# A change to a kernel

A Trainium2 kernel in raw Bass. Each change is traced through the code before it is run; then its result is given, and at the end why.

## The inputs

From the reference program:

~~~python
kernel_name = 'mk_adaln_d2_jaxref_r8_ab4df4'
~~~

The reference program's inputs, by name, type and shape:

~~~text
L0_attn_x: float32 [4, 1024, 128]
L0_attn_Wi: float32 [512, 128]
L0_attn_conv_w: float32 [256, 1, 4]
L0_attn_conv_b: float32 [256]
L0_attn_Wx: float32 [96, 256]
L0_attn_Wdt: float32 [256, 64]
L0_attn_bdt: float32 [256]
L0_attn_A_log: float32 [256, 16]
L0_attn_Dp: float32 [256]
L0_attn_Wo: float32 [128, 256]
L0_ffn_router_w: float32 [8, 128]
L0_ffn_w_gate: float32 [8, 256, 128]
L0_ffn_w_up: float32 [8, 256, 128]
L0_ffn_w_down: float32 [8, 128, 256]
L0_c: float32 [4, 128]
L0_wmod: float32 [128, 768]
L1_attn_W_in: float32 [128, 772]
L1_attn_conv_w: float32 [512, 4]
L1_attn_conv_b: float32 [512]
L1_attn_dt_bias: float32 [4]
L1_attn_A_log: float32 [4]
L1_attn_D: float32 [4]
L1_attn_rms_w: float32 [256]
L1_attn_W_out: float32 [256, 128]
L1_attn_ln_g: float32 [128]
L1_attn_ln_b: float32 [128]
L1_ffn_gate_w: float32 [8, 128]
L1_ffn_gate_b: float32 [8]
L1_ffn_expert_bias: float32 [8]
L1_ffn_w1: float32 [8, 128, 512]
L1_ffn_b1: float32 [8, 512]
L1_ffn_w2: float32 [8, 512, 128]
L1_ffn_b2: float32 [8, 128]
L1_c: float32 [4, 128]
L1_wmod: float32 [128, 768]
~~~

## The kernel

This version passes the check below. Parts that the changes do not touch are left out, as marked.

~~~python
from contextlib import ExitStack
import concourse.bass as bass
from concourse import mybir
ALU = mybir.AluOpType
ACT = mybir.ActivationFunctionType
F32 = mybir.dt.float32
BF16 = mybir.dt.bfloat16
AX = mybir.AxisListType.X
P = 128
NBATCH = 4
SEQ = 1024
TOKENS = NBATCH * SEQ
TILES = TOKENS // P
BT = SEQ // P
COL = 512
# ... lines 16 to 22 left out
RANK = 64
F0 = 256
NE = 8
D_STATE = 128
HEADS = 4
HD = D_IN // HEADS
F1 = 512
# ... lines 30 to 41 stand in the diff
            "dtl_done last_done oc_done fin sq_done tail_step h_step norm_done added conv_step conv_read")
def setup(nc, a, m):
    with ExitStack() as ctx:
        sb = lambda name, shape, dt=F32: ctx.enter_context(nc.sbuf_tensor("su_" + name, shape, dt))
        sem = lambda name: m.kept.enter_context(nc.semaphore("su_" + name))
        ps = ctx.enter_context(nc.psum_tensor("ps_setup", [P, 8, COL], F32))
# ... lines 48 to 59 left out
        gsign = sb("gsign", [P, 2, 2, NBATCH, P])
        gate_raw = sb("gate_raw", [P, 2, 2, NBATCH, P])
        small, big, s_silu, s_modT, s_modB, s_v, s_exp = (
# ... lines 63 to 69 stand in the diff
        lng = sb("lng", [P, P])
        lnb = sb("lnb", [P, P])
        s_early, s_counted = sem("s_early"), sem("s_counted")
        norm = make_norm(nc, ctx, m, 0, 0, [ps[:, 3, :], ps[:, 5, :]])
        block = ctx.enter_context(nc.Block())
        n_small, n_big, n_early = [0], [0], [0]
        @block.sync
        def _(sp):
            def load(dst, src, s=small, n=n_small):
                sp.dma_start(dst, src).then_inc(s, 16)
                n[0] += 1
            sp.dma_start(m.X[:], a["L0_attn_x"].rearrange("b (j p) d -> p (b j) d", p=P)).then_inc(s_x, 16)
            for l, name in ((0, "L0"), (1, "L1")):
                load(cT[:, l, :], a[name + "_cT"], s_early, n_early)
                load(wmod[:, l, :], a[name + "_wmod"], s_early, n_early)
            load(m.ident[:], a["ident"], s_early, n_early)
# ... lines 86 to 91 stand in the diff
            load(m.wz0[:], a["L0_WiT"][:, D_IN:2 * D_IN])
            load(m.tap1[:], a["tap1"])
            load(m.win1[:], a["L1_attn_W_in"][:, D_IN:D_IN + COL])
# ... lines 95 to 115 left out
            load(m.gb1[:, 1, :], a["L1_ffn_expert_bias"].partition_broadcast(P))
            load(m.router[:], a["router_T"], big, n_big)
            load(m.gate1[:], a["gate_T"], big, n_big)
# ... lines 119 to 132 stand in the diff
            act.activation(scT[:], cT[:], ACT.Silu).then_inc(s_silu, 1)
            for b in range(NBATCH):
                norm.root(act, b)
            act.wait_ge(small, 16 * n_small[0])
            act.activation(m.negA0[:], alog0[:], ACT.Exp).then_inc(s_exp, 1)
            act.activation(m.negA1[:], alog1[:], ACT.Exp).then_inc(s_exp, 1)
            act.wait_ge(s_modB, 16)
            for l in range(2):
                for g in range(2):
                    src = ps[:, GATE_BANK[l][g], 0:NBATCH * P].rearrange("p (b d) -> p b d", b=NBATCH)
                    act.activation(gate_raw[:, l, g], src, ACT.Abs).then_inc(s_abs, 1)
            act.wait_ge(s_bank_read, 1)
            for b in range(NBATCH):
                norm.write(act, b)
        @block.tensor
        def _(pe):
            pe.wait_ge(s_silu, 1)
            for l in range(2):
                for j in range(6):
                    mm = pe.matmul(ps[:, 1, (6 * l + j) * NBATCH:(6 * l + j + 1) * NBATCH],
                                   wmod[:, l, j * P:(j + 1) * P], scT[:, l, :], start=True, stop=True)
            mm.then_inc(s_modT, 1)
# ... lines 155 to 172 left out
        def _(dve):
            steps = [0]
            def step(ins):
                steps[0] += 1
                ins.then_inc(s_v, 1)
# ... lines 178 to 180 left out
            dve.wait_ge(s_counted, TILES)
# ... lines 182 to 229 left out
class Norm:
    GROUP = 4
    def moments(self, dve, b):
        T = slice(b * BT, (b + 1) * BT)
        mean, var, tmp = self.mean[:, T], self.var[:, T], self.tmp[:, T]
        stats, chain, before = self.m.stats[:, T], self.chain, 7 * b
# ... lines 236 to 238 left out
        dve.tensor_tensor(var, stats[:, :, 2], stats[:, :, 5], ALU.add).then_inc(chain, 1)
        dve.wait_ge(chain, before + 3)
        dve.tensor_scalar(mean, mean, 0.5, None, ALU.mult).then_inc(chain, 1)
        dve.scalar_tensor_tensor(tmp, tmp, 0.25, tmp, ALU.mult, ALU.mult).then_inc(chain, 1)
        dve.wait_ge(chain, before + 5)
        dve.scalar_tensor_tensor(var, var, 1.0 / P, tmp, ALU.mult, ALU.add).then_inc(chain, 1)
        dve.wait_ge(chain, before + 6)
        dve.tensor_scalar(var, var, EPS, None, ALU.add).then_inc(chain, 1)
    def root(self, act, b):
        T = slice(b * BT, (b + 1) * BT)
        act.wait_ge(self.chain, 7 * b + 7)
        act.activation(self.rstd[:, T], self.var[:, T], ACT.Sqrt).then_inc(self.root_done, 1)
    def normalize(self, dve, b):
        T = slice(b * BT, (b + 1) * BT)
        dve.wait_ge(self.root_done, b + 1)
        dve.reciprocal(self.rstd[:, T], self.rstd[:, T]).then_inc(self.inverted, 1)
# ... lines 255 to 258 left out
    def turn(self, pe, b):
        for g in range(2 * b, 2 * b + 2):
            pe.wait_ge(self.xn_done, (g + 1) * self.GROUP)
            if g >= 2:
                pe.wait_ge(self.written, g - 1)
            for j in range(self.GROUP):
                tr = pe.transpose(self.banks[g % 2][:, j * P:(j + 1) * P], self.xn[:, g * self.GROUP + j, :],
                                  self.m.ident[:])
            tr.then_inc(self.turned, 1)
    def write(self, act, b):
        scale = self.m.scale[:, self.layer, self.sub, b:b + 1]
        shift = self.m.shift[:, self.layer, self.sub, b:b + 1]
        for r in range(2):
            act.wait_ge(self.turned, 2 * b + r + 1)
            act.activation(self.m.hT[:, b, PAD + r * COL:PAD + (r + 1) * COL], self.banks[r], ACT.Identity,
                           bias=shift, scale=scale).then_inc(self.written, 1)
def make_norm(nc, ctx, m, layer, sub, banks):
    norm = Norm()
    sb = lambda name, shape: ctx.enter_context(nc.sbuf_tensor(f"n{layer}{sub}_" + name, shape, F32))
    norm.m, norm.layer, norm.sub, norm.banks = m, layer, sub, banks
    norm.mean, norm.var, norm.rstd, norm.tmp = (sb(n, [P, TILES]) for n in ("mean", "var", "rstd", "tmp"))
    norm.xn = m.rows if (layer, sub) in ROW_NORMS else sb("xn", [P, TILES, P])
    norm.chain, norm.root_done, norm.inverted, norm.xn_done, norm.turned, norm.written = (
        m.kept.enter_context(nc.semaphore(f"n{layer}{sub}_" + n))
        for n in ("chain", "root_done", "inverted", "xn_done", "turned", "written"))
    return norm
def norm_for_experts(nc, a, m, layer):
    with ExitStack() as ctx:
        banks = [ctx.enter_context(nc.psum_tensor(f"n{layer}1_ps{i}", [P, COL], F32))[:] for i in range(2)]
        norm = make_norm(nc, ctx, m, layer, 1, banks)
        modulated = m.kept.enter_context(nc.semaphore(f"n{layer}1_modulated"))
# ... lines 290 to 302 stand in the diff
                norm.moments(dve, b)
            for b in range(NBATCH):
                norm.normalize(dve, b)
        @block.tensor
        def _(pe):
            def logits(b):
                pe.wait_ge(norm.written, 2 * b + 2)
                for t in range(b * BT, (b + 1) * BT):
                    c0 = PAD + t % BT * P
                    pe.matmul(m.logits[:, t * NE:(t + 1) * NE], m.hT[:, b, c0:c0 + P],
                              (m.router, m.gate1)[layer][:], start=True, stop=True)
            for b in range(NBATCH):
                norm.turn(pe, b)
                if b > 0:
                    logits(b - 1)
            logits(NBATCH - 1)
        @block.scalar
        def _(act):
            for b in range(NBATCH):
                norm.root(act, b)
            for b in range(NBATCH):
                norm.write(act, b)
        @block.gpsimd
        def _(pool):
            modulate(pool, m, layer, 1, modulated, norm.turned)
def modulate(pool, m, layer, sub, done, turned=None):
    n = ROW_NORMS.index((layer, sub))
    for b in range(NBATCH):
        if turned:
            pool.wait_ge(turned, 2 * b + 2)
        rows = m.rows[:, b * BT:(b + 1) * BT, :]
# ... lines 334 to 337 left out
def mamba(nc, m):
    UNITS = 2 * N0
    TOTAL = NBATCH * UNITS
    BCS, BUS, HS, DS = 3, 4, 5, 3
# ... lines 342 to 356 left out
    with ExitStack() as ctx:
        sb = lambda name, shape, dt=F32: ctx.enter_context(nc.sbuf_tensor("ma_" + name, shape, dt))
        sem = lambda name: m.kept.enter_context(nc.semaphore("ma_" + name))
        y_ps = [ctx.enter_context(nc.psum_tensor(f"y_ps{i}", [P, SEQ], F32)) for i in range(HALVES)]
        decay = [ctx.enter_context(nc.psum_tensor(f"decay_ps{i}", [P, COL], F32)) for i in range(DS)]
        piece = ctx.enter_context(nc.psum_tensor("piece_ps", [P, COL], F32))
# ... lines 363 to 371 left out
        rows = [nc.dram_tensor(f"bc_rows{b}", (2 * N0, SEQ), F32).ap() for b in range(NBATCH)]
# ... lines 373 to 377 left out
        loaded = [sem(f"loaded{i}") for i in range(BCS)]
        block = ctx.enter_context(nc.Block())
        col = lambda c: slice(c * COL, (c + 1) * COL)
        @block.sync
        def _(sp):
            def store(b):
                sp.wait_ge(piece_read, read_low(b, NCOL - 1))
                sp.dma_start(rows[b], low[RANK:RANK + 2 * N0, :]).then_inc(stored, 16)
            store(0)
            for q in range(NBATCH * N0):
                b, n = q // N0, q % N0
                if n == 12 and b + 1 < NBATCH:
                    store(b + 1)
                if n == 0:
                    sp.wait_ge(stored, 16 * (b + 1))
                if q >= BCS:
                    g = 2 * (q - BCS) + 1
                    sp.wait_ge(product_done, vector_products[g + 1])
                    if pool_products[g + 1]:
                        sp.wait_ge(pool_product_done, pool_products[g + 1])
                sp.dma_start(bc[q % BCS][:], rows[b][2 * n:2 * n + 2, :].partition_broadcast(P)
                             ).then_inc(loaded[q % BCS], 16)
# ... lines 400 to 614 left out
        def _(dve):
# ... lines 616 to 647 left out
            def add_out(b, q):
                dve.wait_ge(out_done, 2 * b + q + 1)
                xs = m.X[:, b * BT + 4 * q:b * BT + 4 * q + 4, :]
                dve.tensor_tensor(xs, xs, piece[:].rearrange("p (t d) -> p t d", t=4), ALU.add).then_inc(x_done, 1)
            def count(b):
# ... lines 653 to 685 left out
def route(nc, a, m, layer):
    choices = CHOICES[layer]
    slots = SLOTS[layer]
    tag = f"r{layer}_"
    with ExitStack() as ctx:
        sb = lambda name, shape, dt=F32: ctx.enter_context(nc.sbuf_tensor(tag + name, shape, dt))
        sem = lambda name: m.kept.enter_context(nc.semaphore(tag + name))
        ahead_ps = ctx.enter_context(nc.psum_tensor(tag + "ahead_ps", [P, TILES * NE], F32))
        total_ps = ctx.enter_context(nc.psum_tensor(tag + "total_ps", [P, TILES * NE], F32))
        R = [P, TILES, NE]
# ... lines 696 to 698 left out
        mx = [sb(f"mx{k}", [P, TILES]) for k in range(choices)]
        first = sb("first", [P, TILES])
        past = sb("past", [P, NE, TILES])
# ... lines 702 to 709 stand in the diff
        @block.tensor
        def _(pe):
            pe.wait_ge(chosen_done, 1)
# ... lines 713 to 718 stand in the diff
                for k in range(choices):
                    act.wait_ge(near_done, k + 1)
                    act.activation(ex[:], val[:], ACT.Exp).then_inc(exp_done, 1)
        @block.vector
        def _(dve):
            steps = [0]
            def then(ins):
                steps[0] += 1
                ins.then_inc(step, 1)
                dve.wait_ge(step, steps[0])
# ... lines 729 to 735 left out
            if layer == 1:
                then(dve.tensor_tensor(lg[:], lgv, m.gb1[:, 0, :].unsqueeze(1).broadcast_to(R), ALU.add))
                first_of_max(lg, onehot[0], mx[0])
                dve.tensor_copy(chosen[:], onehot[0][:]).then_inc(chosen_done, 1)
            else:
# ... lines 741 to 744 left out
                dve.tensor_tensor(chosen[:], onehot[0][:], onehot[1][:], ALU.add).then_inc(chosen_done, 1)
            dve.wait_ge(counted, 1)
            total = total_ps[:].rearrange("p (t e) -> p t e", t=TILES)
            for e in range(NE):
                ins = dve.tensor_tensor_scan(upto[:, :, e], m.ones[:, 0:TILES], total[:, :, e], 0.0, ALU.mult, ALU.add)
# ... lines 750 to 757 left out
            then(dve.tensor_tensor(place[:], place[:], ahead_ps[:].rearrange("p (t e) -> p t e", t=TILES), ALU.add))
            then(dve.tensor_tensor(place[:], place[:], start[:].unsqueeze(1).broadcast_to(R), ALU.add))
# ... lines 760 to 766 stand in the diff
            then(dve.tensor_reduce(owner[:], past_tile[:], AX, ALU.add))
            then(dve.tensor_scalar(owner[:], owner[:], float(NE - 1), None, ALU.min))
            then(dve.tensor_copy(m.owner[:, 0:slots], owner[:]))
            if layer == 0:
                for k in range(choices):
# ... lines 772 to 777 left out
                    dve.tensor_scalar(val[:], val[:], -1.0, 0.0, ALU.mult, ALU.min).then_inc(near_done, 1)
                    dve.wait_ge(exp_done, k + 1)
# ... lines 780 to 970 stand in the diff
    GROUPS = TILES // GROUP
    tag = f"c{layer}_"
    with ExitStack() as ctx:
        sb = lambda name, shape, dt=F32: ctx.enter_context(nc.sbuf_tensor(tag + name, shape, dt))
        sem = lambda name: m.kept.enter_context(nc.semaphore(tag + name))
        BUFFERS = 3
        y = [[sb(f"y{i}_{k}", [P, GROUP, P]) for k in range(choices)] for i in range(BUFFERS)]
        fetched = [sem(f"fetched{i}") for i in range(BUFFERS)]
        summed, x_done, stored, counted = sem("summed"), sem("x_done"), sem("stored"), sem("counted")
# ... lines 980 to 982 left out
        block = ctx.enter_context(nc.Block())
        @block.tensor
        def _(pe):
            if layer == 0:
                for b in range(NBATCH):
                    norm.turn(pe, b)
        @block.scalar
        def _(act):
            if layer == 0:
                for b in range(NBATCH):
                    norm.root(act, b)
                    norm.write(act, b)
        @block.gpsimd
        def _(pool):
            for g in range(GROUPS):
                if g >= BUFFERS:
                    pool.wait_ge(x_done, g - BUFFERS + 1)
                for k in range(choices):
                    for t in range(GROUP):
                        pool.indirect_dma_start(y[g % BUFFERS][k][:, t, :], None, m.ys[layer], bass.IndirectOffsetOnAxis(
                            ap=m.where[:, k, g * GROUP + t:g * GROUP + t + 1], axis=0)).then_inc(fetched[g % BUFFERS], 16)
        @block.vector
        def _(dve):
            n = [0]
            def then(ins):
                n[0] += 1
                ins.then_inc(summed, 1)
                dve.wait_ge(summed, n[0])
            for g in range(GROUPS):
                dve.wait_ge(fetched[g % BUFFERS], 16 * GROUP * choices * (g // BUFFERS + 1))
                ys = y[g % BUFFERS]
                tiles = slice(g * GROUP, (g + 1) * GROUP)
# ... lines 1015 to 1031 left out
        def _(sp):
            if layer == 1:
                for g in range(GROUPS):
                    sp.wait_ge(x_done, g + 1)
                    sp.dma_start(m.out[g // 2, g % 2 * COL:(g % 2 + 1) * COL, :].rearrange("(t p) d -> p t d", p=P),
                                 m.X[:, g * GROUP:(g + 1) * GROUP, :]).then_inc(stored, 16)
                sp.wait_ge(stored, 16 * GROUPS)
def ssd(nc, m):
    with ExitStack() as ctx:
        sb = lambda name, shape, dt=F32: ctx.enter_context(nc.sbuf_tensor("ss_" + name, shape, dt))
        two = lambda name, shape: [sb(f"{name}{i}", shape) for i in range(2)]
        sem = lambda name: m.sems["ss_" + name]
# ... lines 1044 to 1046 left out
        NB = COL // P
# ... lines 1048 to 1055 left out
        outs = sb("outs", [P, TILES, P + 1])
# ... lines 1057 to 1061 left out
        last, lastx = sb("last", [P, HEADS]), sb("lastx", [P, HEADS])
        gm, bt = two("gm", [P, P]), two("bt", [P, P])
        xdt, xdd, S = (two(n, [P, HEADS, HD]) for n in ("xdt", "xdd", "S"))
# ... lines 1065 to 1072 left out
        modulated = m.kept.enter_context(nc.semaphore("ss_modulated"))
        block = ctx.enter_context(nc.Block())
# ... lines 1075 to 1086 left out
        tiles = lambda b, t: ONE + b * BT + t
# ... lines 1088 to 1301 left out
        def _(pool):
            modulate(pool, m, 1, 0, modulated)
            for b in range(NBATCH):
                x = m.X[:, b * BT:(b + 1) * BT, :]
                pool.tensor_tensor(x, x, m.lnb_gate[:, b, :].unsqueeze(1).broadcast_to([P, BT, P]), ALU.add
                                   ).then_inc(added, 1)
            with pool.Fori(0, NBATCH) as b:
                for t in range(BT):
                    if t > 0:
                        pool.wait_ge(cdec_done, states(b, t) + 1)
                        pool.wait_ge(y_done, freed(b, t))
                        pool.tensor_tensor(cts[t % 2][:], cdec[t % 2][:], four(xbc[3][:, tok(t)]), ALU.mult
                                           ).then_inc(cts_done, 1)
                    pool.wait_ge(gm_done, tiles(b, t) + 1)
                    pool.wait_ge(dec_done, tiles(b, t) + 1)
                    pool.wait_ge(y_done, freed(b, t))
                    pool.tensor_tensor(mm_sb[t % 2][:], dec[t % 2][:], four(gm[t % 2][:]), ALU.mult
                                       ).then_inc(m_done, 1)
        @block.vector
        def _(dve):
# ... lines 1322 to 1405 left out
            def then(ins):
                chain[0] += 1
                ins.then_inc(tail_step, 1)
                dve.wait_ge(tail_step, ONE + chain[0])
# ... lines 1410 to 1416 left out
            with dve.Fori(0, NBATCH) as b:
                here = bass.ds(b * BT, BT)
                os, rs, ss_b, stats_b = outs[:, here, 0:P], m.rows[:, here, :], ss[:, here], stats[:, here, :]
                for i in range(BT):
                    one = slice(i, i + 1)
                    dve.scalar_tensor_tensor(os[:, one, :], os[:, one, :], ss_b[:, one], rs[:, one, :],
                                             ALU.mult, ALU.add).then_inc(h_step, 1)
# ... lines 1424 to 1427 left out
            dve.wait_ge(h_step, ONE + 2 * TILES)
# ... lines 1429 to 1440 left out
            with dve.Fori(0, NBATCH) as b:
# ... lines 1442 to 1447 left out
                dve.wait_ge(h_step, ONE + 2 * TILES + b * 2 + 1)
                dve.sem_inc(m.passed, 1)
                xs, stats_b = m.X[:, here, :], m.stats[:, here, :]
                dve.tensor_tensor(xs, xs, o, ALU.add).then_inc(h_step, 1)
                dve.wait_ge(h_step, ONE + 2 * TILES + b * 2 + 2)
# ... lines 1453 to 1455 left out
def build(nc, a, out):
    with ExitStack() as ctx:
        sb = lambda name, shape, dt=F32: ctx.enter_context(nc.sbuf_tensor(name, shape, dt))
        m = Memory()
        m.X = sb("X", [P, TILES, P])
        m.stats = sb("stats", [P, TILES, 6])
        m.hT = sb("hT", [P, NBATCH, PAD + SEQ])
        m.ident = sb("ident", [P, P])
# ... lines 1464 to 1473 stand in the diff
        m.shift_row = sb("shift_row", [P, len(ROW_NORMS), NBATCH, P])
        m.shift = sb("shift", [P, 2, 2, NBATCH])
        m.scale = sb("scale", [P, 2, 2, NBATCH])
        m.gate = sb("gate", [P, 2, 2, NBATCH, P])
# ... lines 1478 to 1485 left out
        m.d1 = sb("d1", [P, HALVES])
        m.wout1 = sb("wout1", [P, HALVES, P])
        m.lng_gate = sb("lng_gate", [P, NBATCH, P])
# ... lines 1489 to 1501 stand in the diff
        m.wz0 = sb0("wz0", [P, D_IN])
        m.cb0 = sb0("cb0", [P, HALVES])
        m.wx = sb0("wx", [P, HALVES, RANK + 2 * N0])
# ... lines 1505 to 1510 left out
        m.sems = {}
        for tag, names in (("ss_", SSD_SEMS), ("so_", SORTED_SEMS)):
            for name in names.split():
# ... lines 1514 to 1533 stand in the diff
            if layer == 0:
                layer0.close()
def kernel(**inputs):
    import numpy as np
    import concourse.bacc as bacc
    from concourse.bass_utils import run_bass_kernel_spmd
# ... lines 1540 to 1546 stand in the diff
    arrays = {
        "L0_cT": laid("L0_c", T), "L1_cT": laid("L1_c", T), "L0_wmod": laid("L0_wmod"), "L1_wmod": laid("L1_wmod"),
        "L0_attn_x": laid("L0_attn_x"), "L0_WiT": laid("L0_attn_Wi", T),
# ... lines 1550 to 1572 stand in the diff
        aps[name] = nc.dram_tensor("in_" + name, v.shape, mybir.dt.from_np(v.dtype), kind="ExternalInput").ap()
    out = nc.dram_tensor("out", (NBATCH, SEQ, P), F32, kind="ExternalOutput").ap()
    build(nc, aps, out)
    r = run_bass_kernel_spmd(nc, [{"in_" + k: v for k, v in arrays.items()}], core_ids=[0])
    return r.results[0]["out"]
~~~

## The check

Each version is built for the chip and then run in the instruction-level simulator with its race detector on. The run must end, and the outputs must be finite and agree with the reference within bounds. A version can fail by a data race, a semaphore race, a deadlock, NaN or inf, wrong values, a read of memory that it has not written, or a refusal by the build. The simulator fills memory that was never written with NaN and refuses most reads of bytes that still belong to an earlier tile. The race detector takes semaphore waits and drains, with what follows from them, as order. Queue order serves between TensorE's matmuls and transposes, except in the row-tile case below; on another engine it does not order a compute instruction's write after an earlier compute instruction's read, whatever the distance. It also counts as data races, when nothing orders them, two engines on one PSUM bank and 32-partition quadrant, reads included; two matmuls from different row tiles of one tiling mode into one bank and quadrant; and two Pool instructions in which different Q7 cores both read or both write the same 16 partitions, the cores being counted from each operand's start partition. A wait on an engine's compute instruction covers its earlier compute instructions. Most reads of SBUF or PSUM bytes last written under another tensor's name are refused, padding included.

## Change 1, to the kernel above

~~~diff
--- before.py
+++ after.py
@@ -30,12 +30,13 @@
 CHOICES = (2, 1)
 SLOTS = tuple(c * TILES + NE for c in CHOICES)
 ROW_NORMS = ((0, 1), (1, 0), (1, 1))
-LATE = (48, 80)
+WIDTH = (3 * F0, 2 * F1 + F1 // P + P)
+LATE = (16, 48)
 class Memory:
     pass
 ONE = 1
-SORTED_SEMS = ("xt_done xt_read up_done act_done wide_done ht_done ht_read out_done out_read "
-               "loaded0 loaded1 stored0 stored1")
+SORTED_SEMS = ("copied turned turn_read up_done act_done ht_done out_done out_read fetched0 fetched1 fetched2 "
+               "fetched3 fetched4 fetched5 fetched6 fetched7 stored0 stored1")
 SSD_SEMS = ("proj_done proj_read dt_done dt_step dt_ready dtt_done dtt_read dA_done cs_done tr_done "
             "csc_done seg_done dec_done cdec_done lastx_done gm_done m_done cts_done xdt_done xdd_done "
             "bt_done y_done st_done s_done s_step yd_done yg_done yq_done o_done "
@@ -63,7 +64,6 @@
             sem(n) for n in ("small", "big", "s_silu", "s_modT", "s_modB", "s_v", "s_exp"))
         s_abs = sem("s_abs")
         s_bank_read = sem("s_bank_read")
-        s_zeros = sem("s_zeros")
         s_x = sem("s_x")
         GATE_BANK = ((0, 2), (4, 6))
         ROW_BANK = ((3, 5), (7, 1), (0, 2))
@@ -86,6 +86,7 @@
             load(m.tri[:], a["tri"])
             load(m.before[:], a["before"])
             load(m.count[:], a["count"].partition_broadcast(P))
+            load(m.ids[:], a["ids"])
             load(cw0[:], a["L0_conv_row"].partition_broadcast(P))
             load(cw1[:], a["L1_conv_row"][:, 0:D_IN].partition_broadcast(P))
             load(win0[:], a["L0_WiT"][:, 0:D_IN])
@@ -119,14 +120,7 @@
             for name, semaphore in m.sems.items():
                 if not name.startswith("so_"):
                     sp.sem_inc(semaphore, ONE)
-            sp.wait_ge(s_zeros, 1)
-            for layer in range(2):
-                sp.dma_start(m.xs[layer].rearrange("(p q) d -> p q d", p=P),
-                             m.zeros[:].unsqueeze(1).broadcast_to([P, SLOTS[layer], P])).then_inc(m.cleared, 16)
             sp.wait_ge(big, 16 * n_big[0])
-        @block.gpsimd
-        def _(pool):
-            pool.memset(m.zeros[:], 0.0).then_inc(s_zeros, 1)
         @block.scalar
         def _(act):
             act.wait_ge(s_early, 16 * n_early[0])
@@ -290,13 +284,16 @@
         block = ctx.enter_context(nc.Block())
         @block.sync
         def _(sp):
+            w = m.w[layer]
             if layer == 0:
-                sp.dma_start(m.wgu[:, :, 0:F0], a["w_gate_T"].rearrange("e k f -> k e f")).then_inc(m.late, 16)
-                sp.dma_start(m.wgu[:, :, F0:2 * F0], a["w_up_T"].rearrange("e k f -> k e f")).then_inc(m.late, 16)
-                sp.dma_start(m.wdown[:], a["w_down_T"].rearrange("e (j p) d -> p e j d", p=P)).then_inc(m.late, 16)
+                sp.dma_start(w[:], a["experts0"]).then_inc(m.late, 16)
             else:
-                sp.dma_start(m.w1[:], a["L1_ffn_w1"].rearrange("e k f -> k e f")).then_inc(m.late, 16)
-                sp.dma_start(m.w2[:], a["L1_ffn_w2"].rearrange("e (j p) d -> p e j d", p=P)).then_inc(m.late, 16)
+                sp.dma_start(w[:, :, 0:WIDTH[1] - P], a["experts1"]).then_inc(m.late, 16)
+                sp.dma_start(w[:, :, WIDTH[1] - P:], a["L1_ffn_b2"].partition_broadcast(P)).then_inc(m.late, 16)
+            for b in range(NBATCH):
+                sp.wait_ge(modulated, 2 * b + 2)
+                sp.dma_start(m.xs[layer][b * SEQ:(b + 1) * SEQ, :].rearrange("(t p) d -> p t d", p=P),
+                             m.rows[:, b * BT:(b + 1) * BT, :]).then_inc(m.rows_stored, 16)
         @block.vector
         def _(dve):
             for b in range(NBATCH):
@@ -702,8 +699,14 @@
         used, upto_e, start = (sb(n, [P, NE]) for n in ("used", "upto_e", "start"))
         past_tile = sb("past_tile", [1, slots, NE])
         owner = sb("owner", [1, slots])
-        step, near_done, exp_done, chosen_done, counted, placed, sent, loaded = (
-            sem(n) for n in "step near_done exp_done chosen_done counted placed sent loaded".split())
+        take_ps = ctx.enter_context(nc.psum_tensor(tag + "take_ps", [P, slots], F32))
+        parts = sb("parts", [P, 2, choices, TILES], mybir.dt.uint32)
+        slot = sb("slot", [P, choices, TILES])
+        spot = sb("spot", [P, choices, TILES])
+        at_spot = sb("at_spot", [P, choices, TILES, P])
+        in_slot = sb("in_slot", [P, choices, TILES, slots])
+        step, near_done, exp_done, chosen_done, counted, marked, taken = (
+            sem(n) for n in "step near_done exp_done chosen_done counted marked taken".split())
         block = ctx.enter_context(nc.Block())
         over = lambda t: t[:].unsqueeze(2).broadcast_to(R)
         numbers = m.count[:, 0:NE].unsqueeze(1).broadcast_to(R)
@@ -713,6 +716,12 @@
             flat = chosen[:].rearrange("p t e -> p (t e)")
             pe.matmul(ahead_ps[:], m.before[:], flat, start=True, stop=True)
             pe.matmul(total_ps[:], m.ones[:], flat, start=True, stop=True).then_inc(counted, 1)
+            for k in range(choices):
+                for t in range(TILES):
+                    pe.wait_ge(marked, 2 * (k * TILES + t) + 2)
+                    mm = pe.matmul(take_ps[:], at_spot[:, k, t, :], in_slot[:, k, t, :], start=(k + t == 0),
+                                   stop=(k == choices - 1 and t == TILES - 1))
+            mm.then_inc(taken, 1)
         @block.scalar
         def _(act):
             if layer == 0:
@@ -760,7 +769,18 @@
             for k in range(choices):
                 then(dve.tensor_tensor(val[:], onehot[k][:], place[:], ALU.mult))
                 then(dve.tensor_reduce(first[:], val[:], AX, ALU.add))
-                dve.tensor_copy(m.where[:, k, :], first[:]).then_inc(placed, 1)
+                then(dve.tensor_copy(m.where[:, k, :], first[:]))
+            where = m.where[:, 0:choices, :]
+            then(dve.tensor_scalar(parts[:, 0], where, 7, None, ALU.logical_shift_right))
+            then(dve.tensor_scalar(parts[:, 1], where, P - 1, None, ALU.bitwise_and))
+            then(dve.tensor_copy(slot[:], parts[:, 0]))
+            then(dve.tensor_copy(spot[:], parts[:, 1]))
+            for k in range(choices):
+                for t in range(TILES):
+                    dve.tensor_scalar(at_spot[:, k, t, :], m.count[:], spot[:, k, t:t + 1], None, ALU.is_equal
+                                      ).then_inc(marked, 1)
+                    dve.tensor_scalar(in_slot[:, k, t, :], m.count[:, 0:slots], slot[:, k, t:t + 1], m.ids[:, t:t + 1],
+                                      ALU.is_equal, ALU.mult).then_inc(marked, 1)
             S = [1, slots, NE]
             then(dve.tensor_tensor(past_tile[:], m.count[0:1, 0:slots].unsqueeze(2).broadcast_to(S),
                                    upto_e[0:1, :].unsqueeze(1).broadcast_to(S), ALU.is_ge))
@@ -780,191 +800,145 @@
                     then(dve.tensor_tensor(ex[:], ex[:], keep[:], ALU.mult))
                     then(dve.tensor_reduce(first[:], ex[:], AX, ALU.add))
                     then(dve.reciprocal(m.weight[:, k, :], first[:]))
-        @block.gpsimd
-        def _(pool):
-            pool.wait_ge(m.cleared, 32)
-            for k in range(choices):
-                pool.wait_ge(placed, k + 1)
-                for t in range(TILES):
-                    pool.indirect_dma_start(m.xs[layer], bass.IndirectOffsetOnAxis(ap=m.where[:, k, t:t + 1], axis=0),
-                                            m.rows[:, t, :], None).then_inc(sent, 16)
-            pool.wait_ge(sent, 16 * choices * TILES)
+            dve.wait_ge(taken, 1)
+            then(dve.tensor_copy(m.take[:, 0:slots], take_ps[:]))
         @block.sync
         def _(sp):
-            if layer == 0:
-                sp.wait_ge(m.late, LATE[0])
-            else:
-                sp.dma_start(m.b1[:], a["L1_ffn_b1"].partition_broadcast(P)).then_inc(loaded, 16)
-                sp.dma_start(m.b2[:], a["L1_ffn_b2"].partition_broadcast(P)).then_inc(loaded, 16)
-                sp.wait_ge(loaded, 32)
-                sp.wait_ge(m.late, LATE[1])
+            sp.wait_ge(m.late, LATE[layer])
 def sorted_experts(nc, m, layer):
     slots = SLOTS[layer]
     FB = (F0 if layer == 0 else F1) // P
-    FW = FB * P
-    GROUP = 4
-    BODY = 2 * GROUP
-    turns = slots // BODY
+    UP = 2 * F0 if layer == 0 else F1
+    width = WIDTH[layer]
+    GROUP, READ = 4, 8
+    ROWS, WS, HS = 8, 4, 3
     tag = f"s{layer}_"
     with ExitStack() as ctx:
         sb = lambda name, shape, dt=F32: ctx.enter_context(nc.sbuf_tensor(tag + name, shape, dt))
+        sem = lambda name: m.sems["so_" + name]
+        base = layer * SLOTS[0]
         ps = lambda name: [ctx.enter_context(nc.psum_tensor(f"{tag}{name}{i}", [P, COL], F32)) for i in range(2)]
-        xt_ps, up_ps, ht_ps, out_ps = ps("xt_ps"), ps("up_ps"), ps("ht_ps"), ps("out_ps")
-        rows = [sb(f"rows{i}", [P, GROUP, P]) for i in range(2)]
+        xt_ps, up_ps, out_ps = ps("xt_ps"), ps("up_ps"), ps("out_ps")
+        rows = [sb(f"rows{i}", [P, P]) for i in range(ROWS)]
         outs = [sb(f"outs{i}", [P, GROUP, P]) for i in range(2)]
         xt = [sb(f"xt{i}", [P, P]) for i in range(2)]
-        act_g = [sb(f"act_g{i}", [P, FW]) for i in range(2)]
-        wide = [sb(f"wide{i}", [P, FW]) for i in range(2)]
-        ht = [sb(f"ht{i}", [P, FW]) for i in range(2)]
-        (xt_done, xt_read, up_done, act_done, wide_done, ht_done, ht_read, out_done, out_read, loaded0, loaded1,
-         stored0, stored1) = (m.sems["so_" + n] for n in SORTED_SEMS.split())
-        loaded, stored = (loaded0, loaded1), (stored0, stored1)
-        before = layer * SLOTS[0]
-        before_dma = 16 * (before // BODY)
+        act_g = [sb(f"act_g{i}", [P, F0]) for i in range(2)] if layer == 0 else None
+        ht = [sb(f"ht{i}", [P, FB * P]) for i in range(HS)]
+        w = [sb(f"w{i}", [P, width]) for i in range(WS)]
+        copied, turned, turn_read, up_done, act_done, ht_done, out_done, out_read = (
+            sem(n) for n in "copied turned turn_read up_done act_done ht_done out_done out_read".split())
+        fetched = [sem(f"fetched{i}") for i in range(ROWS)]
+        stored = [sem(f"stored{i}") for i in range(2)]
         block = ctx.enter_context(nc.Block())
-        w_up = m.wgu if layer == 0 else m.w1
-        w_down = m.wdown if layer == 0 else m.w2
-        def wait(engine, semaphore, count, j):
-            if not (isinstance(j, int) and j + count < 1):
-                engine.wait_ge(semaphore, before + j + count)
+        @block.gpsimd
+        def _(pool):
+            pool.wait_ge(m.rows_stored, 16 * NBATCH * (layer + 1))
+            for s in range(slots):
+                if s >= ROWS:
+                    pool.wait_ge(turned, base + s - ROWS + 1)
+                pool.indirect_dma_start(rows[s % ROWS][:], None, m.xs[layer], bass.IndirectOffsetOnAxis(
+                    ap=m.take[:, s:s + 1], axis=0)).then_inc(fetched[s % ROWS], 16)
+        @block.tensor
+        def _(pe):
+            def turn(s):
+                pe.wait_ge(fetched[s % ROWS], 16 * ((base + s) // ROWS + 1))
+                if s >= 2:
+                    pe.wait_ge(turn_read, base + s - 1)
+                pe.transpose(xt_ps[s % 2][:, 0:P], rows[s % ROWS][:], m.ident[:]).then_inc(turned, 1)
+            def widen(s):
+                pe.wait_ge(copied, base + s + 1)
+                pe.wait_ge(turn_read, base + s + 1)
+                if s >= 2:
+                    pe.wait_ge(ht_done, base + s - 1)
+                for f in range(UP // P):
+                    mm = pe.matmul(up_ps[s % 2][:, f * P:(f + 1) * P], w[s % WS][:, f * P:(f + 1) * P], xt[s % 2][:],
+                                   start=True, stop=True)
+                mm.then_inc(up_done, 1)
+            def narrow(s):
+                pe.wait_ge(ht_done, base + s + 1)
+                if s >= 2:
+                    pe.wait_ge(out_read, base + s - 1)
+                for f in range(FB):
+                    mm = pe.matmul(out_ps[s % 2][:, 0:P], ht[s % HS][:, f * P:(f + 1) * P],
+                                   w[s % WS][:, UP + f * P:UP + (f + 1) * P], start=(f == 0), stop=(f == FB - 1))
+                mm.then_inc(out_done, 1)
+            for i in range(slots + 3):
+                if i < slots:
+                    turn(i)
+                if 1 <= i < slots + 1:
+                    widen(i - 1)
+                if i >= 3:
+                    narrow(i - 3)
+        @block.scalar
+        def _(act):
+            def read_turned(s):
+                act.wait_ge(turned, base + s + 1)
+                if s >= 2:
+                    act.wait_ge(up_done, base + s - 1)
+                act.activation(xt[s % 2][:], xt_ps[s % 2][:, 0:P], ACT.Copy).then_inc(turn_read, 1)
+            def activate(s):
+                act.wait_ge(up_done, base + s + 1)
+                if layer == 0:
+                    if s >= 2:
+                        act.wait_ge(ht_done, base + s - 1)
+                    act.activation(act_g[s % 2][:], up_ps[s % 2][:, 0:F0], ACT.Silu).then_inc(act_done, 1)
+                else:
+                    if s >= HS:
+                        act.wait_ge(out_done, base + s - HS + 1)
+                    for f in range(FB):
+                        ins = act.activation(ht[s % HS][:, f * P:(f + 1) * P], up_ps[s % 2][:, f * P:(f + 1) * P],
+                                             ACT.Relu, bias=w[s % WS][:, 2 * F1 + f:2 * F1 + f + 1])
+                    ins.then_inc(ht_done, 1)
+            for i in range(slots + 1):
+                if i < slots:
+                    read_turned(i)
+                if i >= 1:
+                    activate(i - 1)
+        @block.vector
+        def _(dve):
+            registers = [dve.alloc_register(f"{tag}owner{i}") for i in range(READ)]
+            def copy_weights(s):
+                if s % READ == 0:
+                    dve.load(registers, m.owner[0:1, s:s + READ])
+                if s >= WS:
+                    dve.wait_ge(out_done, base + s - WS + 1)
+                expert = dve.snap(registers[s % READ], min_val=0, max_val=NE - 1)
+                dve.tensor_copy(w[s % WS][:], m.w[layer][:, bass.ds(expert, 1), :].rearrange("p o f -> p (o f)")
+                                ).then_inc(copied, 1)
+            def multiply(s):
+                dve.wait_ge(act_done, base + s + 1)
+                if s >= HS:
+                    dve.wait_ge(out_done, base + s - HS + 1)
+                dve.tensor_tensor(ht[s % HS][:], up_ps[s % 2][:, F0:2 * F0], act_g[s % 2][:], ALU.mult
+                                  ).then_inc(ht_done, 1)
+            def read_out(s):
+                g, t = s // GROUP, s % GROUP
+                if t == 0 and g >= 2:
+                    dve.wait_ge(stored[g % 2], 16 * (base // (2 * GROUP) + g // 2))
+                dve.wait_ge(out_done, base + s + 1)
+                dst = outs[g % 2][:, t, :]
+                if layer == 0:
+                    dve.tensor_copy(dst, out_ps[s % 2][:, 0:P]).then_inc(out_read, 1)
+                else:
+                    dve.tensor_tensor(dst, out_ps[s % 2][:, 0:P], w[s % WS][:, 2 * F1 + FB:2 * F1 + FB + P], ALU.add
+                                      ).then_inc(out_read, 1)
+            copy_weights(0)
+            copy_weights(1)
+            for i in range(slots + 4):
+                if layer == 0 and 1 <= i < slots + 1:
+                    multiply(i - 1)
+                if i >= 4:
+                    read_out(i - 4)
+                if i + 2 < slots:
+                    copy_weights(i + 2)
         @block.sync
         def _(sp):
-            def load(g, s, slot_used):
-                if slot_used:
-                    sp.wait_ge(xt_done, before + g * GROUP - GROUP)
-                sp.dma_start(rows[s][:], m.xs[layer][bass.ds(g * (GROUP * P), GROUP * P), :].rearrange(
-                    "(q p) d -> p q d", p=P)).then_inc(loaded[s], 16)
-            load(0, 0, False)
-            load(1, 1, False)
-            with sp.Fori(1, turns) as i:
-                for s in range(2):
-                    load(i * 2 + s, s, True)
-        @block.gpsimd
-        def _(pool):
-            with pool.Fori(0, turns) as i:
-                for s in range(2):
-                    g = i * 2 + s
-                    pool.wait_ge(out_read, before + g * GROUP + GROUP)
-                    pool.dma_start(m.ys[layer][bass.ds(g * (GROUP * P), GROUP * P), :].rearrange(
-                        "(q p) d -> p q d", p=P), outs[s][:]).then_inc(stored[s], 16)
-            for s in range(2):
-                pool.wait_ge(stored[s], before_dma + 16 * turns)
-        @block.tensor
-        def _(pe):
-            def turn_rows(j, k):
-                if k % GROUP == 0:
-                    pe.wait_ge(loaded[k // GROUP], before_dma + (j - k + BODY) * (16 // BODY))
-                wait(pe, xt_read, -1, j)
-                pe.transpose(xt_ps[k % 2][:, 0:P], rows[k // GROUP][:, k % GROUP, :], m.ident[:]).then_inc(xt_done, 1)
-            def owner(j):
-                return pe.value_load(m.owner[0:1, bass.ds(j, 1)], min_val=0, max_val=NE - 1)
-            def widen(j, k, e):
-                wait(pe, wide_done, -1, j)
-                wait(pe, xt_read, 1, j)
-                pe.matmul(up_ps[k % 2][:], xt[k % 2][:], w_up[:, bass.ds(e, 1), :].rearrange("p o f -> p (o f)"),
-                          start=True, stop=True).then_inc(up_done, 1)
-            def turn_wide(j, k):
-                wait(pe, ht_read, -1, j)
-                wait(pe, wide_done, 1, j)
-                for f in range(FB):
-                    tr = pe.transpose(ht_ps[k % 2][:, f * P:(f + 1) * P], wide[k % 2][:, f * P:(f + 1) * P], m.ident[:])
-                tr.then_inc(ht_done, 1)
-            def narrow(j, k, e):
-                wait(pe, out_read, -1, j)
-                wait(pe, ht_read, 1, j)
-                for f in range(FB):
-                    mm = pe.matmul(out_ps[k % 2][:, 0:P], ht[k % 2][:, f * P:(f + 1) * P],
-                                   w_down[:, bass.ds(e, 1), f, :].rearrange("p o d -> p (o d)"),
-                                   start=(f == 0), stop=(f == FB - 1))
-                mm.then_inc(out_done, 1)
-            def step(base, k, tiles, last_step, wide_owner):
-                at = [(base + k - n, (k - n) % BODY) for n in range(4)]
-                if 0 in tiles:
-                    turn_rows(*at[0])
-                if 1 in tiles:
-                    widen(*at[1], owner(at[1][0]) if wide_owner is None else wide_owner)
-                narrow_owner = owner(at[3][0]) if 3 in tiles else None
-                wide_owner = owner(at[0][0]) if 0 in tiles and not last_step else None
-                if 2 in tiles:
-                    turn_wide(*at[2])
-                if 3 in tiles:
-                    narrow(*at[3], narrow_owner)
-                return wide_owner
-            e = None
-            for k in range(BODY):
-                e = step(0, k, range(min(k, 3) + 1), k == BODY - 1, e)
-            with pe.Fori(1, turns) as i:
-                e = None
-                for k in range(BODY):
-                    e = step(i * BODY, k, range(4), k == BODY - 1, e)
-            for k in range(3):
-                step(slots, k, range(k + 1, 4), True, None)
-        @block.scalar
-        def _(act):
-            def evacuate_rows(j, k):
-                wait(act, up_done, -1, j)
-                wait(act, xt_done, 1, j)
-                act.activation(xt[k % 2][:], xt_ps[k % 2][:, 0:P], ACT.Copy).then_inc(xt_read, 1)
-            def silu(j, k):
-                if layer == 0:
-                    wait(act, wide_done, -1, j)
-                    wait(act, up_done, 1, j)
-                    act.activation(act_g[k % 2][:], up_ps[k % 2][:, 0:FW], ACT.Silu).then_inc(act_done, 1)
-            def evacuate_wide(j, k):
-                wait(act, out_done, -1, j)
-                wait(act, ht_done, 1, j)
-                act.activation(ht[k % 2][:], ht_ps[k % 2][:, 0:FW], ACT.Copy if layer == 0 else ACT.Relu
-                               ).then_inc(ht_read, 1)
-            stages = (evacuate_rows, silu, evacuate_wide)
-            def step(base, k, first=0, last=len(stages) - 1):
-                for n in range(first, last + 1):
-                    stages[n](base + k - n, (k - n) % BODY)
-            for k in range(BODY):
-                step(0, k, last=min(k, len(stages) - 1))
-            with act.Fori(1, turns) as i:
-                for k in range(BODY):
-                    step(i * BODY, k)
-            for k in range(len(stages) - 1):
-                step(slots, k, first=k + 1)
-        @block.vector
-        def _(dve):
-            def widened(j, k):
-                if layer == 0:
-                    wait(dve, ht_done, -1, j)
-                    wait(dve, act_done, 1, j)
-                    dve.tensor_tensor(wide[k % 2][:], up_ps[k % 2][:, FW:2 * FW], act_g[k % 2][:],
-                                      ALU.mult).then_inc(wide_done, 1)
-                else:
-                    e = dve.value_load(m.owner[0:1, bass.ds(j, 1)], min_val=0, max_val=NE - 1)
-                    wait(dve, ht_done, -1, j)
-                    wait(dve, up_done, 1, j)
-                    dve.tensor_tensor(wide[k % 2][:], up_ps[k % 2][:], m.b1[:, bass.ds(e * F1, F1)],
-                                      ALU.add).then_inc(wide_done, 1)
-            def none(j, k):
-                pass
-            def narrowed(j, k):
-                dst = outs[k // GROUP][:, k % GROUP, :]
-                if layer == 1:
-                    e = dve.value_load(m.owner[0:1, bass.ds(j, 1)], min_val=0, max_val=NE - 1)
-                if k % GROUP == 0 and not (isinstance(j, int) and j < BODY):
-                    dve.wait_ge(stored[k // GROUP], before_dma + (j - k) * (16 // BODY))
-                wait(dve, out_done, 1, j)
-                if layer == 0:
-                    dve.tensor_copy(dst, out_ps[k % 2][:, 0:P]).then_inc(out_read, 1)
-                else:
-                    dve.tensor_tensor(dst, out_ps[k % 2][:, 0:P], m.b2[:, bass.ds(e * P, P)], ALU.add
-                                      ).then_inc(out_read, 1)
-            stages = (widened, none, narrowed)
-            def step(base, k, first=0, last=len(stages) - 1):
-                for n in range(first, last + 1):
-                    stages[n](base + k - n, (k - n) % BODY)
-            for k in range(BODY):
-                step(0, k, last=min(k, len(stages) - 1))
-            with dve.Fori(1, turns) as i:
-                for k in range(BODY):
-                    step(i * BODY, k)
-            for k in range(len(stages) - 1):
-                step(slots, k, first=k + 1)
+            for g in range(slots // GROUP):
+                sp.wait_ge(out_read, base + (g + 1) * GROUP)
+                sp.dma_start(m.ys[layer][g * GROUP * P:(g + 1) * GROUP * P, :].rearrange("(q p) d -> p q d", p=P),
+                             outs[g % 2][:]).then_inc(stored[g % 2], 16)
+            for r in range(2):
+                sp.wait_ge(stored[r], 16 * ((base + slots) // (2 * GROUP)))
 def combine(nc, m, layer):
     choices = CHOICES[layer]
     GROUP = 4
@@ -1464,10 +1438,11 @@
         m.tri = sb("tri", [P, P])
         m.ones = sb("ones", [P, P])
         m.before = sb("before", [P, P])
-        m.zeros = sb("zeros", [P, P])
-        m.count = sb("count", [P, max(SLOTS)])
+        m.count = sb("count", [P, P])
+        m.ids = sb("ids", [P, TILES])
         m.count128 = sb("count128", [P, TILES])
         m.where = sb("where", [P, 2, TILES], mybir.dt.uint32)
+        m.take = sb("take", [P, max(SLOTS)], mybir.dt.uint32)
         m.weight = sb("weight", [P, 2, TILES])
         m.owner = sb("owner", [1, max(SLOTS)], mybir.dt.int32)
         m.scale_row = sb("scale_row", [P, len(ROW_NORMS), NBATCH, P])
@@ -1489,13 +1464,13 @@
         m.lnb_gate = sb("lnb_gate", [P, NBATCH, P])
         m.gate1 = sb("gate1", [P, NE])
         m.gb1 = sb("gb1", [P, 2, NE])
-        m.xs = [nc.dram_tensor(f"xs{layer}", (SLOTS[layer] * P, P), F32).ap() for layer in range(2)]
+        m.xs = [nc.dram_tensor(f"xs{layer}", (TOKENS, P), F32).ap() for layer in range(2)]
         m.ys = [nc.dram_tensor(f"ys{layer}", (SLOTS[layer] * P, P), F32).ap() for layer in range(2)]
         m.out = out
         m.kept = ctx
         m.passed = ctx.enter_context(nc.semaphore("passed"))
         m.late = ctx.enter_context(nc.semaphore("late"))
-        m.cleared = ctx.enter_context(nc.semaphore("cleared"))
+        m.rows_stored = ctx.enter_context(nc.semaphore("rows_stored"))
         layer0 = ctx.enter_context(ExitStack())
         sb0 = lambda name, shape, dt=F32: layer0.enter_context(nc.sbuf_tensor(name, shape, dt))
         m.wc0 = sb0("wc0", [P, TAPS, D_IN])
@@ -1514,20 +1489,15 @@
                 m.sems[tag + name] = ctx.enter_context(nc.semaphore(tag + name))
         setup(nc, a, m)
         mamba(nc, m)
-        m.wgu = sb0("wgu", [P, NE, 2 * F0])
-        m.wdown = sb0("wdown", [P, NE, F0 // P, P])
+        m.w = [sb0("w0", [P, NE, WIDTH[0]]), None]
         late = lambda name, shape: ctx.enter_context(nc.sbuf_tensor(name, shape, F32, side="right"))
         m.rows = late("rows", [P, TILES, P])
         for layer in range(2):
             if layer == 1:
                 ssd(nc, m)
-                m.w1 = late("w1", [P, NE, F1])
-                m.w2 = late("w2", [P, NE, F1 // P, P])
+                m.w[1] = late("w1", [P, NE, WIDTH[1]])
             with nc.psum_tensor(f"logits{layer}", [P, COL], F32) as m.logits:
                 norm_for_experts(nc, a, m, layer)
-                if layer == 1:
-                    m.b1 = late("b1", [P, NE * F1])
-                    m.b2 = late("b2", [P, NE * P])
                 route(nc, a, m, layer)
             sorted_experts(nc, m, layer)
             combine(nc, m, layer)
@@ -1540,7 +1510,16 @@
     def laid(name, f=lambda v: v):
         return np.ascontiguousarray(f(np.asarray(inputs[name])))
     T = lambda v: v.T
-    last2 = lambda v: v.transpose(0, 2, 1)
+    def by_row(name):
+        v = np.asarray(inputs[name])
+        return v.reshape(NE, -1, P, v.shape[-1]).transpose(2, 0, 1, 3).reshape(P, NE, -1)
+    def experts0():
+        gate, up, down = (np.asarray(inputs["L0_ffn_w_" + n]).transpose(0, 2, 1) for n in ("gate", "up", "down"))
+        down = down.reshape(NE, F0 // P, P, P).transpose(2, 0, 1, 3).reshape(P, NE, F0)
+        return np.ascontiguousarray(np.concatenate([gate.transpose(1, 0, 2), up.transpose(1, 0, 2), down], axis=2))
+    def experts1():
+        b1 = np.asarray(inputs["L1_ffn_b1"]).reshape(NE, F1 // P, P).transpose(2, 0, 1)
+        return np.ascontiguousarray(np.concatenate([by_row("L1_ffn_w1"), by_row("L1_ffn_w2"), b1], axis=2))
     def pairs(v):
         b_and_c = v[RANK:].reshape(2, N0, D_IN).transpose(1, 0, 2).reshape(2 * N0, D_IN)
         return np.concatenate([v[:RANK], b_and_c], axis=0).T
@@ -1550,23 +1529,22 @@
         "L0_conv_row": laid("L0_attn_conv_w", lambda v: v[:, 0, :].T), "L0_WxT": laid("L0_attn_Wx", pairs),
         "L0_WdtT": laid("L0_attn_Wdt", T), "L0_WoT": laid("L0_attn_Wo", T),
         "L1_conv_row": laid("L1_attn_conv_w", T),
-        "router_T": laid("L0_ffn_router_w", T), "w_gate_T": laid("L0_ffn_w_gate", last2),
-        "w_up_T": laid("L0_ffn_w_up", last2), "w_down_T": laid("L0_ffn_w_down", last2),
+        "router_T": laid("L0_ffn_router_w", T), "experts0": experts0(), "experts1": experts1(),
         "gate_T": laid("L1_ffn_gate_w", T),
     }
     arrays["tap1"] = laid("L1_attn_conv_w", lambda v: v.reshape(-1, P, TAPS).transpose(1, 0, 2))
     for short, name in (("cb0", "L0_attn_conv_b"), ("bdt0", "L0_attn_bdt"), ("dp0", "L0_attn_Dp"),
                         ("cb1", "L1_attn_conv_b"), ("rms", "L1_attn_rms_w")):
         arrays[short] = laid(name, lambda v: v.reshape(-1, P).T)
-    arrays["L1_ffn_b1"] = laid("L1_ffn_b1", lambda v: v.reshape(-1))
     for name in ("L0_attn_A_log L1_attn_W_in L1_attn_dt_bias L1_attn_A_log L1_attn_D L1_attn_W_out L1_attn_ln_g "
-                 "L1_attn_ln_b L1_ffn_gate_b L1_ffn_expert_bias L1_ffn_w1 L1_ffn_w2").split():
+                 "L1_attn_ln_b L1_ffn_gate_b L1_ffn_expert_bias").split():
         arrays[name] = laid(name)
-    arrays["L1_ffn_b2"] = laid("L1_ffn_b2", lambda v: v.reshape(-1))
+    arrays["L1_ffn_b2"] = laid("L1_ffn_b2")
     arrays["ident"] = np.eye(P, dtype=np.float32)
     arrays["tri"] = np.triu(np.ones((P, P), np.float32))
     arrays["before"] = np.triu(np.ones((P, P), np.float32), 1)
-    arrays["count"] = np.arange(max(SLOTS), dtype=np.float32)
+    arrays["count"] = np.arange(P, dtype=np.float32)
+    arrays["ids"] = np.arange(TOKENS, dtype=np.float32).reshape(TILES, P).T.copy()
     nc = bacc.Bacc("TRN2", target_bir_lowering=False, num_devices=1)
     aps = {}
     for name, v in arrays.items():
~~~

### Trace

1. The hunks in order.
   - Constants: `WIDTH` = (768, 1156), `LATE` = (16, 48), `SORTED_SEMS` has 18 names.
   - Setup: `s_zeros`, the memset and the `xs` clearing go; `m.ids` is loaded.
   - `norm_for_experts`: packed weights go to `m.w[layer]`, and SP stores `m.rows` to `xs`.
   - `route`: `take_ps`, `parts`, `slot`, `spot`, `at_spot`, `in_slot`, `marked` and `taken` come; the scatter goes.
   - `sorted_experts`: rewritten with unrolled loops, gathers by `m.take`, and weights copied into `w[s % 4]`.
   - `build` and the host: `count` is 128 wide, `take`, `xs` is [4096, 128], `experts0` and `experts1`.

2. Do the packed widths agree? SLOTS are 72 and 40. Layer 0 packs gate 256, up 256 and down 256, which is 768. Layer 1 packs w1 512, w2 512 and b1 4, which is 1028 = 1156 - 128; `L1_ffn_b2`, now [8, 128], fills 1028:1156. One DMA gives `late` 16, and two more give 48. These agree with `LATE`.

3. Are the stored rows the tokens that `ids` names? `xs` row t*128+p comes from `m.rows[p, t]`, and `ids[p, t]` = t*128+p. SP waits `modulated` at 2, 4, 6, 8. The increment lines in `modulate` are left out, so that count cannot be checked. The gather waits `rows_stored` at 64, then 128, which are full totals. The same wait protects `m.rows` from the later norm.

4. Does `take` come out right? `where` is split by a shift of 7 and a mask of 127, both on uint32 data, which the Trainium skill's page on DVE scalar operands gives as exact raw-bit operations. Each step uses `then`, so `slot` and `spot` have landed. The matmul sums `at_spot[p, spot] * in_slot[p, slot]`, with one token per place. `start=(k + t == 0)` holds once. An empty place yields id 0, a finite row. PE waits `marked` 2, then 4, up to 128 for two choices. DVE reads `take_ps` only after `taken`. Place 4 KiB into PSUM, even if ahead and total are packed after `logits`, leaves `take_ps` in its own bank.

5. Space at layer 0's route: `at_spot` takes 2*32*128*4 = 32 KiB and `in_slot` 18 KiB. `w0` is 24 KiB, as `wgu` and `wdown` together were. In layer 1, 36992 bytes replace 52 KiB of weights and biases. The whole total cannot be formed from the printed lines.

6. Gathers: `fetched[s % 8]` waits 16*((base+s)//8+1). With base 0 it runs 16 to 144; with base 72, s=0 needs 160 after 144. A row buffer is refilled at `turned >= base+s-7`, so slot s-8 is transposed. One transfer is in flight per semaphore.

7. Orientation and banks. `widen` gives [features, tokens] in four 128-column pieces, and the Relu bias is then per partition, from columns 1024..1027. `narrow` gives [tokens, D] from columns 512 upward. `xt_ps` is reused after `turn_read` s-1, `up_ps` after `ht_done` s-1, and `out_ps` after `out_read` s-1. In layer 0 DVE reads `up_ps` only after `act_done`. No bank meets two engines.

8. Can it stall? DVE at i waits for `narrow(i-2)` inside `copy_weights(i+2)`. PE issues it at trip i+1, after `widen(i)`, which needs `copied >= base+i+1`; copy i was issued at trip i-2. It also needs `out_read >= base+i-3`, given by `read_out(i-4)` just before. In layer 0 `multiply(i-2)` came at trip i-1. First and last trips follow the same counts. Output stores count 9 per buffer, then 14, matching (base+slots)//8. No cycle appears.

9. Who reads `w` last? PE's `narrow(s)` does, and `copy_weights(s+4)` waits `out_done >= base+s+1`, which covers it. ACT's bias read precedes `ht_done`, hence `narrow(s)`, and is covered too. In layer 1 a third reader exists: `read_out` uses `w[s % WS][:, 2 * F1 + FB:2 * F1 + FB + P]`. Does slot s's bias still stand there?

10. Run DVE in layer 1: before the loop come copies 0 and 1. i=0: copy 2. i=1: copy 3. i=2: copy 4 into `w[0]`, after `out_done >= 73`. i=3: copy 5 into `w[1]`. i=4: `read_out(0)` reads `w[0]`, which now holds slot 4's expert. At i=20, `read_out(16)` reads `w[0]`, filled by copy 20 at i=18. At i=39, `read_out(35)` reads copy 39's bias. Only i=40..43 read their own slot, because copies end at 39. So slots 0 to 35 get the `b2` row of the expert four slots later. That is wrong wherever the two owners differ.

11. Do the owners differ? Slots are sorted by expert, and 32 token tiles spread over eight experts within 40 slots. Crossing every expert boundary, up to four slots take the next expert's bias. The bytes are finite and carry the same tensor name, so no memory check refuses them.

12. Is this a race as well? The next overwrite, copy i+4, waits for `narrow(i)`, which waited `out_read >= base+i-1`; that covers `read_out(i-4)`. The read after copy i has two DVE instructions between and no semaphore for that copy. The Trainium skill's VectorE page reports a stale read for adjacent instructions and says one intervening op removes it. A report here is possible, less likely than the value error.

13. Weighed: gathers, PSUM, counts and packing hold on the printed lines. The layer 1 `b2` read from a recycled weight buffer happens on every schedule, and goes straight through `ys` and `combine` to the output. The forecast is finite but wrong values; the remaining doubt is the size of `b2` and the detector's view of the same-engine read.

Verdict before the run: it gives wrong values (chance of passing: 8 in 100).

### Result

The version failed with a data race.

~~~text
RaceCondition: Single-core race (core 0)
READ(s1_w0) without proper synchronization with prior op WRITE(s1_w0) which is DVE instruction #2137, but this READ is only synchronized with DVE instructions through #2136.
Prior Instruction I-13314 : DVE TensorCopy out=[dt.float32@s1_w0_set:[[1156, 128], [1, 1156]]] in=[dt.float32@w1_set:R[DVE_tmp_13319][[9248, 128], [1, 1156]]]  update:S[so_copied]++1
Current Instruction I-13332 : DVE TensorTensor wait:S[so_out_done]>=73 out=[dt.float32@s1_outs0_set:[[512, 128], [1, 128]]] in=[dt.float32@s1_out_ps0_set:[[512, 128], [1, 128]], dt.float32@s1_w0_set+1028:[[1156, 128], [1, 128]]] op=AluOpType.add  update:S[so_out_read]++1
~~~

## Trying a fix

Steps 9 and 10 found it: I-13332, waiting `so_out_done` 73, is `read_out(0)`; `s1_w0` at +1028 is the bias, and I-13314, DVE #2137, is copy 4. The repair needs slot s's own expert row; resident `m.w[1]` supplies it without deeper buffers.

~~~diff
--- before.py
+++ after.py
@@ -921,5 +921,7 @@
                     dve.tensor_copy(dst, out_ps[s % 2][:, 0:P]).then_inc(out_read, 1)
                 else:
-                    dve.tensor_tensor(dst, out_ps[s % 2][:, 0:P], w[s % WS][:, 2 * F1 + FB:2 * F1 + FB + P], ALU.add
+                    expert = dve.value_load(m.owner[0:1, bass.ds(s, 1)], min_val=0, max_val=NE - 1)
+                    bias = m.w[layer][:, bass.ds(expert, 1), 2 * F1 + FB:2 * F1 + FB + P].rearrange("p o f -> p (o f)")
+                    dve.tensor_tensor(dst, out_ps[s % 2][:, 0:P], bias, ALU.add
                                       ).then_inc(out_read, 1)
             copy_weights(0)
~~~

`m.w[1]` and `m.owner` stay unwritten during this block, so the bias read meets no overwrite and names the right expert. The remaining readers of `w[s % WS]`, ACT and PE, precede `out_done`, which the copy awaits. No count or space total changes. The risks are register pressure from 40 unrolled `value_load` calls beside the eight held registers, and a value error that the race hid; both look small. Chance of passing: 86 in 100.

The patched version passed the check.

The run confirms that the patched version passes, outputs included; it was not run on a chip. The patch cures the fault: the bias comes from the row of slot s's own expert, in a tensor that nothing overwrites here. It gives up reading the bias from the copied buffer, one part of the change, while columns 1028:1156 are still copied and no longer read. All gathers and weight copies remain.

## Why change 1 failed

The check takes semaphore waits and drains, with what follows from them, as order; queue order serves between TensorE's matmuls and transposes, except in the row-tile case, and not between DVE's compute instructions, so DVE's FIFO does not order this read after the copy. Before the change `m.b2` was resident and indexed by the loaded owner, so no recycling could reach it. A chip would be harmed: DVE is FIFO, so slot 0 gets slot 4's bias row, wrong where the owners differ (not run).

The trace in hindsight. Steps 9 and 10 found the faulty lines. Step 12 then misjudged the first failure: "A report here is possible, less likely than the value error."

It carried the VectorE page's measurement, that one intervening DVE op removes the stale read, over to the detector, which applies a stricter rule. Following the newest `out_done` wait that DVE passed before this read, copy 5's at 74, back through `narrow(1)` and `widen(3)` reaches only `copied` 76, which is copy 3; copy 4 raises it to 77. The run stopped at the race, before outputs were compared.

Step 12 also miscounted: between copy 4 and `read_out(0)` stands one DVE data instruction, copy 5. Two stand there only in later trips.

To carry over. When weights are copied into a rotating buffer, list every reader, including a late bias read on the copying engine itself, and compare its trip with that of the copy that recycles the slot. Then check which copy the reader's semaphore value actually covers, since DVE queue order does not satisfy this detector.
